# Reordering the pipeline-fill slots of the Mamba phase on the scalar and vector queues, and spreading the z projection differently over a slot

A Trainium2 kernel in raw Bass, reviewed for correctness before it was run.

## The reference

~~~python
import numpy as np
import jax
import jax.numpy as jnp
def _softmax(x, axis=-1):
    return jax.nn.softmax(x, axis=axis)
def _gelu(x):
    return jax.nn.gelu(x, approximate=True)
def _silu(x):
    return jax.nn.silu(x)
def _sigmoid(x):
    return jax.nn.sigmoid(x)
def _layernorm(x, axis=-1, eps=1e-05):
    m = jnp.mean(x, axis=axis, keepdims=True)
    v = jnp.var(x, axis=axis, keepdims=True)
    return (x - m) / jnp.sqrt(v + eps)
def _scatter_add(tgt, idx, src, axis=0):
    return tgt.at[idx].add(src)
def _segment_sum(src, seg, n):
    return jax.ops.segment_sum(src, seg, n)
kernel_name = 'mk_sandwich_d1_jaxref_r4_6f7819'
def setup_inputs(seed: int=0):
    np.random.seed(seed)
    _w = jnp.asarray
    def _L0_attn_setup():
        import jax, jax.numpy as jnp
        import numpy as np
        from jax import lax
        D_MODEL = 256
        D_STATE = 16
        D_CONV = 4
        EXPAND = 2
        D_INNER = EXPAND * D_MODEL
        DT_RANK = (D_MODEL + 15) // 16
        LN_EPS = 1e-05
        def _mamba_block(x, ln_g, ln_b, W_in, conv_w, conv_b, W_xproj, W_dt, b_dt, A_log, D, W_out):
            B, L, _ = x.shape
            mu = jnp.mean(x, axis=-1, keepdims=True)
            var = jnp.var(x, axis=-1, keepdims=True)
            h = (x - mu) * lax.rsqrt(var + LN_EPS) * ln_g + ln_b
            xz = jnp.einsum('bld,de->ble', h, W_in)
            u, z = jnp.split(xz, 2, axis=-1)
            u_t = jnp.transpose(u, (0, 2, 1))
            u_t = lax.conv_general_dilated(u_t, conv_w, window_strides=(1,), padding=[(D_CONV - 1, 0)], feature_group_count=D_INNER, dimension_numbers=('NCH', 'OIH', 'NCH'))
            u_t = u_t + conv_b[None, :, None]
            u = jax.nn.silu(jnp.transpose(u_t, (0, 2, 1)))
            x_dbl = jnp.einsum('bld,de->ble', u, W_xproj)
            dt, Bm, Cm = jnp.split(x_dbl, [DT_RANK, DT_RANK + D_STATE], axis=-1)
            dt = jax.nn.softplus(jnp.einsum('blr,rd->bld', dt, W_dt) + b_dt)
            A = -jnp.exp(A_log)
            dA = jnp.exp(jnp.einsum('bld,dn->bldn', dt, A))
            dBu = jnp.einsum('bld,bln->bldn', dt * u, Bm)
            def step(hc, inp):
                dA_t, dBu_t, C_t = inp
                hc = dA_t * hc + dBu_t
                y_t = jnp.einsum('bdn,bn->bd', hc, C_t)
                return (hc, y_t)
            h0 = jnp.zeros((B, D_INNER, D_STATE), x.dtype)
            xs = (jnp.transpose(dA, (1, 0, 2, 3)), jnp.transpose(dBu, (1, 0, 2, 3)), jnp.transpose(Cm, (1, 0, 2)))
            _, ys = lax.scan(step, h0, xs)
            y = jnp.transpose(ys, (1, 0, 2)) + u * D
            y = y * jax.nn.silu(z)
            out = jnp.einsum('bld,dm->blm', y, W_out)
            return x + out
        key = jax.random.key(seed)
        ks = jax.random.split(key, 12)
        s = 0.02
        x = jax.random.normal(ks[0], (2, 512, D_MODEL), dtype=jnp.float32)
        params = {'x': x, 'ln_g': jnp.ones((D_MODEL,), jnp.float32), 'ln_b': jnp.zeros((D_MODEL,), jnp.float32), 'W_in': jax.random.normal(ks[1], (D_MODEL, 2 * D_INNER), jnp.float32) * s, 'conv_w': jax.random.normal(ks[2], (D_INNER, 1, D_CONV), jnp.float32) * 0.2, 'conv_b': jnp.zeros((D_INNER,), jnp.float32), 'W_xproj': jax.random.normal(ks[3], (D_INNER, DT_RANK + 2 * D_STATE), jnp.float32) * s, 'W_dt': jax.random.normal(ks[4], (DT_RANK, D_INNER), jnp.float32) * 0.1, 'b_dt': jax.random.normal(ks[5], (D_INNER,), jnp.float32) * 0.1, 'A_log': jnp.log(jnp.tile(jnp.arange(1.0, D_STATE + 1.0, dtype=jnp.float32), (D_INNER, 1))), 'D': jnp.ones((D_INNER,), jnp.float32), 'W_out': jax.random.normal(ks[6], (D_INNER, D_MODEL), jnp.float32) * s}
        return params
    _L0_attn_in = _L0_attn_setup()
    def _L0_ffn_setup():
        import jax, jax.numpy as jnp
        import numpy as np
        SWIGLU_ALPHA = 1.702
        SWIGLU_LIMIT = 7.0
        TOP_K = 4
        key = jax.random.key(seed)
        k = jax.random.split(key, 5)
        B, S, D, E, I = (2, 256, 256, 8, 512)
        return {'hidden_states': jax.random.normal(k[0], (B, S, D), dtype=jnp.float32), 'router_weight': jax.random.normal(k[1], (E, D), dtype=jnp.float32) * 0.02, 'router_bias': jnp.zeros((E,), dtype=jnp.float32), 'gate_up_proj': jax.random.normal(k[2], (E, 2 * I, D), dtype=jnp.float32) * 0.02, 'gate_up_proj_bias': jnp.zeros((E, 2 * I), dtype=jnp.float32), 'down_proj': jax.random.normal(k[3], (E, D, I), dtype=jnp.float32) * 0.02, 'down_proj_bias': jnp.zeros((E, D), dtype=jnp.float32)}
    _L0_ffn_in = _L0_ffn_setup()
    _d = {'L0_attn_x': _L0_attn_in['x'], 'L0_attn_ln_g': _L0_attn_in['ln_g'], 'L0_attn_ln_b': _L0_attn_in['ln_b'], 'L0_attn_W_in': _L0_attn_in['W_in'], 'L0_attn_conv_w': _L0_attn_in['conv_w'], 'L0_attn_conv_b': _L0_attn_in['conv_b'], 'L0_attn_W_xproj': _L0_attn_in['W_xproj'], 'L0_attn_W_dt': _L0_attn_in['W_dt'], 'L0_attn_b_dt': _L0_attn_in['b_dt'], 'L0_attn_A_log': _L0_attn_in['A_log'], 'L0_attn_D': _L0_attn_in['D'], 'L0_attn_W_out': _L0_attn_in['W_out'], 'L0_ffn_router_weight': _L0_ffn_in['router_weight'], 'L0_ffn_router_bias': _L0_ffn_in['router_bias'], 'L0_ffn_gate_up_proj': _L0_ffn_in['gate_up_proj'], 'L0_ffn_gate_up_proj_bias': _L0_ffn_in['gate_up_proj_bias'], 'L0_ffn_down_proj': _L0_ffn_in['down_proj'], 'L0_ffn_down_proj_bias': _L0_ffn_in['down_proj_bias']}
    _x0 = _d['L0_attn_x']
    _d['L0_attn_x'] = jax.random.normal(jax.random.fold_in(jax.random.key(seed), 1), (2, 4096, 256), dtype=_x0.dtype)
    del _x0
    return _d
def reference(L0_attn_x, L0_attn_ln_g, L0_attn_ln_b, L0_attn_W_in, L0_attn_conv_w, L0_attn_conv_b, L0_attn_W_xproj, L0_attn_W_dt, L0_attn_b_dt, L0_attn_A_log, L0_attn_D, L0_attn_W_out, L0_ffn_router_weight, L0_ffn_router_bias, L0_ffn_gate_up_proj, L0_ffn_gate_up_proj_bias, L0_ffn_down_proj, L0_ffn_down_proj_bias):
    def _L0_attn_ref(x, ln_g, ln_b, W_in, conv_w, conv_b, W_xproj, W_dt, b_dt, A_log, D, W_out):
        import jax, jax.numpy as jnp
        import numpy as np
        from jax import lax
        D_MODEL = 256
        D_STATE = 16
        D_CONV = 4
        EXPAND = 2
        D_INNER = EXPAND * D_MODEL
        DT_RANK = (D_MODEL + 15) // 16
        LN_EPS = 1e-05
        def _mamba_block(x, ln_g, ln_b, W_in, conv_w, conv_b, W_xproj, W_dt, b_dt, A_log, D, W_out):
            B, L, _ = x.shape
            mu = jnp.mean(x, axis=-1, keepdims=True)
            var = jnp.var(x, axis=-1, keepdims=True)
            h = (x - mu) * lax.rsqrt(var + LN_EPS) * ln_g + ln_b
            xz = jnp.einsum('bld,de->ble', h, W_in)
            u, z = jnp.split(xz, 2, axis=-1)
            u_t = jnp.transpose(u, (0, 2, 1))
            u_t = lax.conv_general_dilated(u_t, conv_w, window_strides=(1,), padding=[(D_CONV - 1, 0)], feature_group_count=D_INNER, dimension_numbers=('NCH', 'OIH', 'NCH'))
            u_t = u_t + conv_b[None, :, None]
            u = jax.nn.silu(jnp.transpose(u_t, (0, 2, 1)))
            x_dbl = jnp.einsum('bld,de->ble', u, W_xproj)
            dt, Bm, Cm = jnp.split(x_dbl, [DT_RANK, DT_RANK + D_STATE], axis=-1)
            dt = jax.nn.softplus(jnp.einsum('blr,rd->bld', dt, W_dt) + b_dt)
            A = -jnp.exp(A_log)
            dA = jnp.exp(jnp.einsum('bld,dn->bldn', dt, A))
            dBu = jnp.einsum('bld,bln->bldn', dt * u, Bm)
            def step(hc, inp):
                dA_t, dBu_t, C_t = inp
                hc = dA_t * hc + dBu_t
                y_t = jnp.einsum('bdn,bn->bd', hc, C_t)
                return (hc, y_t)
            h0 = jnp.zeros((B, D_INNER, D_STATE), x.dtype)
            xs = (jnp.transpose(dA, (1, 0, 2, 3)), jnp.transpose(dBu, (1, 0, 2, 3)), jnp.transpose(Cm, (1, 0, 2)))
            _, ys = lax.scan(step, h0, xs)
            y = jnp.transpose(ys, (1, 0, 2)) + u * D
            y = y * jax.nn.silu(z)
            out = jnp.einsum('bld,dm->blm', y, W_out)
            return x + out
        return _mamba_block(x, ln_g, ln_b, W_in, conv_w, conv_b, W_xproj, W_dt, b_dt, A_log, D, W_out)
    def _L0_ffn_ref(hidden_states, router_weight, router_bias, gate_up_proj, gate_up_proj_bias, down_proj, down_proj_bias):
        import jax, jax.numpy as jnp
        import numpy as np
        SWIGLU_ALPHA = 1.702
        SWIGLU_LIMIT = 7.0
        TOP_K = 4
        B, S, D = hidden_states.shape
        E = router_weight.shape[0]
        x = hidden_states.reshape(-1, D)
        N = x.shape[0]
        logits = x @ router_weight.T + router_bias
        topk_logits, topk_idx = jax.lax.top_k(logits, TOP_K)
        topk_w = jax.nn.softmax(topk_logits.astype(jnp.float32), axis=-1)
        combine = jnp.zeros((N, E), dtype=jnp.float32)
        combine = combine.at[jnp.arange(N)[:, None], topk_idx].set(topk_w)
        gate_up = jnp.einsum('nd,ejd->nej', x, gate_up_proj) + gate_up_proj_bias
        gate, up = jnp.split(gate_up, 2, axis=-1)
        gate = jnp.minimum(gate, SWIGLU_LIMIT)
        up = jnp.clip(up, -SWIGLU_LIMIT, SWIGLU_LIMIT)
        act = (up + 1.0) * gate * jax.nn.sigmoid(SWIGLU_ALPHA * gate)
        out = jnp.einsum('nei,edi->ned', act, down_proj) + down_proj_bias
        y = jnp.einsum('ned,ne->nd', out, combine.astype(out.dtype))
        return y.reshape(B, S, D)
    x = L0_attn_x
    x = x + _layernorm(_L0_attn_ref(_layernorm(x, axis=-1), L0_attn_ln_g, L0_attn_ln_b, L0_attn_W_in, L0_attn_conv_w, L0_attn_conv_b, L0_attn_W_xproj, L0_attn_W_dt, L0_attn_b_dt, L0_attn_A_log, L0_attn_D, L0_attn_W_out), axis=-1)
    x = x + _layernorm(_L0_ffn_ref(_layernorm(x, axis=-1), L0_ffn_router_weight, L0_ffn_router_bias, L0_ffn_gate_up_proj, L0_ffn_gate_up_proj_bias, L0_ffn_down_proj, L0_ffn_down_proj_bias), axis=-1)
    return x
_drawn_inputs = setup_inputs
def setup_inputs(seed=0):
    import zlib
    import numpy as np
    out = dict(_drawn_inputs(seed))
    spreads = {'L0_attn_ln_g': (1.0, 0.6),
     'L0_attn_ln_b': (0.0, 0.8),
     'L0_attn_conv_b': (0.0, 0.515),
     'L0_attn_D': (1.0, 0.6),
     'L0_ffn_router_bias': (0.0, 0.1),
     'L0_ffn_gate_up_proj_bias': (0.0, 0.1),
     'L0_ffn_down_proj_bias': (0.0, 0.1)}
    factors = {'L0_attn_W_in': 3.611,
     'L0_attn_conv_w': 3.792,
     'L0_attn_W_xproj': 8.0,
     'L0_attn_W_dt': 8.0,
     'L0_attn_b_dt': 8.0,
     'L0_attn_A_log': 8.0,
     'L0_attn_W_out': 3.44}
    for name, (base, spread) in spreads.items():
        noise = np.random.default_rng([zlib.crc32(name.encode()), seed]).standard_normal(out[name].shape)
        drawn = base * np.exp(spread * noise) if base else spread * noise
        out[name] = jnp.asarray(drawn.astype(out[name].dtype))
    for name, factor in factors.items():
        out[name] = (out[name] * factor).astype(out[name].dtype)
    return out
~~~

## The kernel before

This version passed the check below.

Parts that the change does not touch are left out, as marked.

~~~python
import concourse.bass as bass
from concourse import mybir
from contextlib import ExitStack
F32 = mybir.dt.float32
F32R = mybir.dt.float32r
I32 = mybir.dt.int32
U32 = mybir.dt.uint32
ALU = mybir.AluOpType
ACT = mybir.ActivationFunctionType
AX = mybir.AxisListType
P = 128
BATCH, L, DM = 2, 4096, 256
TOK = BATCH * L
DI = 2 * DM
NS = 16
RANK = 16
TAPS = 4
KD = DM // P
KJ = DI // P
XD = RANK + 2 * NS
NB = TOK // P
CB = 8
CT = CB * P
NQ = NB // CB * NS
RB = 2 * CB
RH = RB + 2
RS = 32
EPS = 1e-5
E, TOPK, FF = 8, 4, 512
KF = FF // P
UT = 512
UB = UT // P
REGION = TOK + UT
NU = TOK * TOPK // UT + E - 1
RBUF = 4
ROW = DM + 2
LIMIT, ALPHA = 7.0, 1.702
HALO = TAPS - 1
LAG_CONV = 1
LAG_INNER = 2
LAG_SCAN = LAG_INNER + CB
LAG_BACK = LAG_SCAN + CB
LAG_ROUTE = LAG_BACK + 1
class Span:
    def __init__(self, i, lo, hi):
        self.i, self.lo, self.hi = i, lo, hi
    def __add__(self, n):
        return Span(self.i + n if n else self.i, self.lo + n, self.hi + n)
    def times(self, n):
        return Span(self.i * n, self.lo * n, self.hi * n)
# ... lines 51 to 57 left out
def sandwich(nc, t, out, debug):
    ctx = ExitStack()
    with ctx:
        def sb(name, shape, dt=F32):
            return ctx.enter_context(nc.sbuf_tensor(name, shape, dt))
        def ps(name, shape, dt=F32):
            return ctx.enter_context(nc.psum_tensor(name, shape, dt))
        def sem(name):
            return ctx.enter_context(nc.semaphore(name))
        scan_b = nc.dram_tensor("scan_b", (NS, TOK), F32, kind="Internal").ap()
        x1_d = out if debug else nc.dram_tensor("x1_d", (TOK, DM), F32, kind="Internal").ap()
        xn_d = nc.dram_tensor("xn_d", (TOK, DM), F32, kind="Internal").ap()
        xs_d = nc.dram_tensor("xs_d", (E * REGION, ROW), F32, kind="Internal").ap()
        y_d = nc.dram_tensor("y_d", (TOK + UT, DM), F32, kind="Internal").ap()
# ... lines 72 to 75 left out
        with ExitStack() as lg:
            if not debug:
                w_gu = lg.enter_context(nc.sbuf_tensor("w_gu", [P, E, KD, 2 * FF], F32))
                w_dn = lg.enter_context(nc.sbuf_tensor("w_dn", [P, E, KF, DM], F32))
                route(nc, ctx, t, xn_d, xs_d, y_d, logits, units, w_gu, w_dn)
                experts(nc, ctx, t, xs_d, y_d, ident, units, w_gu, w_dn)
        if not debug:
            finish(nc, ctx, x1_d, y_d, out)
def mamba(nc, outer, t, scan_b, x1_d, xn_d, logits, ident):
    with ExitStack() as ctx:
        def sb(name, shape, dt=F32):
            return ctx.enter_context(nc.sbuf_tensor(name, shape, dt))
        def ps(name, shape, dt=F32):
            return ctx.enter_context(nc.psum_tensor(name, shape, dt))
# ... lines 90 to 104 left out
        f_agg = sb("f_agg", [P, 2])
        f_ln = sb("f_ln", [P, 4])
        f_rr = sb("f_rr", [P, 1])
        stat = sb("stat", [P, RS, 4])
# ... lines 109 to 142 left out
        names = """loaded consts_dve consts_pool a_exp consts
            sp_carrier dve_carrier pe_carrier x_loaded f_stats f_aggr f_mv f_lnv f_r1 f_v2 f_lnv2 f_r2 f_rr_s f_h0 xT_done hT_done
            up_done up_copied conv_first conv_m conv_a conv_done halo_done
            u_done xd_done xd_copied ct_done c_copied dt_done dtx_done dt_abs dt_exp dt_one dt_rest dt_ln dt_pos dt_ready w_ready
# ... lines 147 to 151 left out
        s = {n: outer.enter_context(nc.semaphore(n)) for n in names}
# ... lines 153 to 156 left out
        def slots(eng, body):
            T = NB
            cuts = [0, LAG_CONV, LAG_INNER, LAG_INNER + 1, LAG_SCAN, LAG_SCAN + 1, LAG_BACK, LAG_ROUTE, LAG_ROUTE + 1, T - 1, T, T + LAG_CONV, T + LAG_INNER,
                    T + LAG_SCAN - 1, T + LAG_SCAN, T + LAG_SCAN + 1, T + LAG_BACK - 1, T + LAG_BACK, T + LAG_ROUTE]
            for lo, hi in zip(cuts, cuts[1:]):
                run = {
                    "front": lo < T,
                    "conv": LAG_CONV <= lo < T + LAG_CONV,
                    "inner": LAG_INNER <= lo < T + LAG_INNER,
                    "scan": LAG_SCAN <= lo < T + LAG_SCAN,
                    "back": LAG_BACK <= lo < T + LAG_BACK,
                    "route": LAG_ROUTE <= lo < T + LAG_ROUTE,
                    "sum0": LAG_SCAN < lo < T + LAG_SCAN + 1,
# ... lines 170 to 181 left out
        def _(eng):
# ... lines 183 to 220 left out
            def body(at, run):
                if run["front"] and at.hi < NB - 1:
                    load_x(at + 1)
                if run["scan"]:
                    if at.lo == LAG_SCAN:
                        load_b(Span(0, 0, 0))
                    load_b((at + -LAG_SCAN).times(2) + 1)
                if run["back"]:
                    load_again(at + -LAG_BACK)
                if run["inner"]:
                    store_b(at + -LAG_INNER)
                if run["scan"] and at.hi < NB + LAG_SCAN - 1:
                    load_b((at + -LAG_SCAN).times(2) + 2)
                if run["back"]:
                    store_back(at + -LAG_BACK)
            slots(eng, body)
# ... lines 237 to 240 left out
        def _(eng):
# ... lines 242 to 249 left out
            def dbu_tile(q, j):
# ... lines 251 to 254 left out
                eng.tensor_tensor(dbu[:, j, :], w_ring[:, j, chunk_cols(q)],
                                  b_rows[:, bass.ds(ring(q, 2), 1), :].rearrange("p a d -> p (a d)"),
                                  ALU.mult).then_inc(s["dbu_done"], 1)
            def conv(b, k):
                if k == 0:
                    wait(eng, s["up_copied"], b, lambda i: i + 1)
# ... lines 261 to 280 left out
            def body(at, run):
                q = (at + -LAG_SCAN).times(2)
                taps = {(0, 2): 0, (0, 3): 1, (1, 0): 2}
                for half in range(2):
                    for j in range(KJ):
                        if run["scan"]:
                            dbu_tile(q + half, j)
                        if run["conv"] and (half, j) in taps:
                            conv(at + -LAG_CONV, taps[half, j])
                            if taps[half, j] == HALO - 1:
                                keep_halo(at + -LAG_CONV)
                        if run["inner"] and (half, j) == (1, 2):
                            dt_times_u(at + -LAG_INNER)
            slots(eng, body)
        @block.scalar
        def _(eng):
# ... lines 297 to 308 left out
            def silus(at, run):
                if run["inner"]:
# ... lines 311 to 315 left out
                    eng.activation(u_blk[:, :, :], conv_acc[:, :, :], ACT.Silu).then_inc(s["u_done"], 1)
                if run["back"]:
                    b = at + -LAG_BACK
                    wait(eng, s["z_done"], b, lambda i: i + 1)
                    wait(eng, s["yg_done"], b, lambda i: i)
                    if run["inner"]:
                        wait(eng, s["udT_done"], at + -LAG_INNER, lambda i: i)
                    else:
                        eng.wait_ge(s["udT_done"], NB)
                    eng.activation(sz[:, :, :].rearrange("p j t -> p (j t)"), p_b[:, :], ACT.Silu).then_inc(s["sz_done"], 1)
            def rstd(src, ready, ln, ln_sem, dst, dst_sem, at, n=1):
                wait(eng, s[ready], at, lambda i: i + 1)
                eng.activation(ln, src, ACT.Ln, bias=keep_eps[:, 0:1]).then_inc(s[ln_sem], 1)
# ... lines 329 to 348 left out
            def softplus_ln(b):
                wait(eng, s["dt_rest"], b, lambda i: i + 1)
                eng.activation(dt_w[:, :, :], dt_w[:, :, :], ACT.Ln).then_inc(s["dt_ln"], 1)
            def h_copy(b):
                wait(eng, s["xT_done"], b, lambda i: i + 1)
                wait(eng, s["z_done"], b, lambda i: i - RH + 1)
# ... lines 355 to 358 left out
            def u_copy(b):
# ... lines 360 to 367 left out
                last.then_inc(s["conv_first"], 1)
            def u_times_d(b, back):
                wait(eng, s["udT_done"], b, lambda i: i)
                if back:
                    wait(eng, s["yg_done"], back, lambda i: i + 1)
                wait(eng, s["u_done"], b, lambda i: i + 1)
                for j in range(KJ):
                    eng.activation(u_d[:, j, :], u_blk[:, j, :], ACT.Copy,
                                   scale=chan[:, 1, j:j + 1]).then_inc(s["ud_done"], 1)
            def y_start(b):
                wait(eng, s["udT_done"], b, lambda i: i + 1)
                wait(eng, s["y_copied"], b, lambda i: i - RB + 1)
                eng.activation(y_acc[:, bass.ds(ring(b, RB), 1), :].rearrange("p a d -> p (a d)"),
                               p_f[:, :], ACT.Copy).then_inc(s["y_init"], 1)
            def y_copy(b):
                wait(eng, s["stt_done"], b, lambda i: (i // CB) * (CB * NS) + (NS - 1) * CB + i % CB + 1)
                wait(eng, s["yT_done"], b, lambda i: i)
                eng.activation(y_blk[:, :], y_acc[:, bass.ds(ring(b, RB), 1), :].rearrange("p a d -> p (a d)"),
                               ACT.Copy).then_inc(s["y_copied"], 1)
            def x2_copy(b):
                wait(eng, s["x2T_done"], b, lambda i: i + 1)
                eng.activation(x2T[:, :, :].rearrange("p k t -> p (k t)"), p_f[:, DM:2 * DM], ACT.Copy).then_inc(s["x2_copied"], 1)
            def stat_col(b, c):
                return stat[:, bass.ds(ring(b, RS), 1), c:c + 1].rearrange("p a c -> p (a c)")
            def body(at, run):
                q = (at + -LAG_SCAN).times(2)
                inner, back, route = at + -LAG_INNER, at + -LAG_BACK, at + -LAG_ROUTE
                scan = run["scan"]
                if scan:
                    exp_da(q, 0)
                silus(at, run)
                if run["inner"] or run["back"]:
                    eng.preload_act_table_set("natural_log_exp_and_others")
                if scan:
                    exp_da(q, 1)
                if run["back"]:
                    y_copy(back)
                if run["conv"]:
                    u_copy(at + -LAG_CONV)
                if scan:
                    exp_da(q, 2)
                if run["inner"]:
                    xd_copy(inner)
                if run["front"]:
                    rstd(stat_col(at, 1), "f_mv", f_ln[:, 0:1], "f_lnv", stat_col(at, 2), "f_r1", at)
                if run["inner"]:
                    c_copy(inner)
                if scan:
                    exp_da(q, 3)
                if run["inner"]:
                    u_times_d(inner, back if run["back"] else None)
                    softplus(inner)
                if scan:
                    exp_da(q + 1, 0)
                if run["front"]:
                    rstd(f_ln[:, 1:2], "f_v2", f_ln[:, 2:3], "f_lnv2", f_ln[:, 3:4], "f_r2", at)
                if run["inner"]:
                    softplus_ln(inner)
                if scan:
                    exp_da(q + 1, 1)
                if run["inner"]:
                    y_start(inner)
                if scan:
                    exp_da(q + 1, 2)
                if run["back"]:
                    rstd(b_mv[:, 1:2], "m_mv", b_r[:, 0:1], "m_ln", b_r[:, 1:2], "m_r", back)
                if scan:
                    exp_da(q + 1, 3)
                if run["front"]:
                    h_copy(at)
                if run["route"]:
                    x2_copy(route)
                if run["back"]:
                    rstd(b_mv[:, 3:4], "n_mv", b_r[:, 2:3], "n_ln", b_r[:, 3:4], "n_r", back)
            slots(eng, body)
        @block.vector
        def _(eng):
            eng.memset(keep_chunk[:, :], 1.0)
            eng.memset(keep_block[:, :], 1.0)
            eng.memset(keep_eps[:, :], EPS)
            eng.memset(ln_one[:, :], 1.0)
            eng.memset(h_last[:, :, :], 0.0).then_inc(s["consts_dve"], 1)
            eng.wait_ge(s["consts_dve"], 1)
            eng.memset(keep_chunk[:, L // CT - 1::L // CT], 0.0).then_inc(s["consts_dve"], 1)
            eng.memset(keep_block[:, L // P - 1:L // P], 0.0).then_inc(s["consts_dve"], 1)
            eng.wait_ge(s["a_exp"], 1)
            eng.tensor_scalar(a_neg[:, :, :], a_neg[:, :, :], -1.0, None, ALU.mult).then_inc(s["consts_dve"], 1)
            def stat_col(b, c, n=1):
                return stat[:, bass.ds(ring(b, RS), 1), c:c + n].rearrange("p a c -> p (a c)")
            def x_of(b):
                return x_in[:, bass.ds(ring(b, 2), 1), :].rearrange("p a d -> p (a d)")
            def front_stats(b):
                wait(eng, s["x_loaded"], b, lambda i: 16 * (i + 1))
                eng.bn_stats(f_st[:, :], x_of(b)).then_inc(s["f_stats"], 1)
            def front_aggr(b):
                wait(eng, s["f_stats"], b, lambda i: i + 1)
                alone(eng, s["dve_carrier"])
                eng.bn_aggr(f_agg[:, :], f_st[:, :]).then_inc(s["f_aggr"], 1)
            def front_keep(b):
                wait(eng, s["f_aggr"], b, lambda i: i + 1)
                eng.tensor_copy(stat_col(b, 0, 2), f_agg[:, :]).then_inc(s["f_mv"], 1)
            def front_var(b):
                wait(eng, s["f_r1"], b, lambda i: i + 1)
                eng.tensor_scalar(f_ln[:, 1:2], stat_col(b, 1), stat_col(b, 2), stat_col(b, 2),
                                  ALU.mult, ALU.mult).then_inc(s["f_v2"], 1)
            def front_norm(b):
                wait(eng, s["f_r2"], b, lambda i: i + 1)
                eng.tensor_tensor(f_rr[:, :], stat_col(b, 2), f_ln[:, 3:4], ALU.mult).then_inc(s["f_rr_s"], 1)
                wait(eng, s["f_rr_s"], b, lambda i: i + 1)
                wait(eng, s["xT_done"], b, lambda i: i)
                eng.tensor_scalar(h0[:, :], x_of(b), stat_col(b, 0), f_rr[:, 0:1],
                                  ALU.subtract, ALU.mult).then_inc(s["f_h0"], 1)
            def dt_bias(b):
                wait(eng, s["dt_done"], b, lambda i: i + 1)
# ... lines 482 to 495 left out
            def dt_keep(b):
                wait(eng, s["dt_pos"], b, lambda i: i + 1)
                eng.scalar_tensor_tensor(out=dt_ring[:, :, ring_cols(b)], in0=dt_x[:, :, :], scalar=ln_one[:, 0:1],
                                         in1=dt_e[:, :, :], op0=ALU.subtract, op1=ALU.subtract)\
                   .then_inc(s["dt_ready"], 1)
            def scan(q, half, j):
                wait(eng, s["da_done"], q, lambda i: KJ * i + j + 1)
                wait(eng, s["dbu_done"], q, lambda i: KJ * i + j + 1)
# ... lines 504 to 526 left out
                wait(eng, s["sz_done"], b, lambda i: i + 1)
                wait(eng, s["o_done"], b, lambda i: i)
                eng.tensor_tensor(ygT[:, :, :].rearrange("p j t -> p (j t)"), p_b[:, :],
                                  sz[:, :, :].rearrange("p j t -> p (j t)"), ALU.mult).then_inc(s["yg_done"], 1)
                wait(eng, s["xa_loaded"], b, lambda i: 16 * (i + 1))
                eng.tensor_scalar(xhat[:, :], x_again[:, :], stat_col(b, 0), stat_col(b, 2),
                                  ALU.subtract, ALU.mult).then_inc(s["xh_done"], 1)
            def mamba_out(b):
                wait(eng, s["o_done"], b, lambda i: i + 1)
                wait(eng, s["xh_done"], b, lambda i: i + 1)
                eng.tensor_tensor(xhat[:, :], p_b[:, 0:DM], xhat[:, :], ALU.add).then_inc(s["mo_done"], 1)
            def m_stats(b):
                wait(eng, s["mo_done"], b, lambda i: i + 1)
                eng.bn_stats(b_st[:, 0:6], xhat[:, :]).then_inc(s["m_stats"], 1)
            def m_aggr(b):
                wait(eng, s["m_stats"], b, lambda i: i + 1)
                alone(eng, s["dve_carrier"])
                eng.bn_aggr(b_mv[:, 0:2], b_st[:, 0:6]).then_inc(s["m_mv"], 1)
            def m_norm(b):
                wait(eng, s["m_r"], b, lambda i: i + 1)
                eng.tensor_scalar(xhat[:, :], xhat[:, :], b_mv[:, 0:1], b_r[:, 1:2],
                                  ALU.subtract, ALU.mult).then_inc(s["x1n_done"], 1)
            def residual(b):
                wait(eng, s["x1n_done"], b, lambda i: i + 1)
                wait(eng, s["x1_stored"], b, lambda i: 16 * i)
                eng.tensor_tensor(x1[:, :], xhat[:, :], x_again[:, :], ALU.add).then_inc(s["x1_done"], 1)
            def n_stats(b):
                wait(eng, s["x1_done"], b, lambda i: i + 1)
                eng.bn_stats(b_st[:, 6:12], x1[:, :]).then_inc(s["n_stats"], 1)
            def n_aggr(b):
                wait(eng, s["n_stats"], b, lambda i: i + 1)
                alone(eng, s["dve_carrier"])
                eng.bn_aggr(b_mv[:, 2:4], b_st[:, 6:12]).then_inc(s["n_mv"], 1)
            def norm2(b):
                wait(eng, s["n_r"], b, lambda i: i + 1)
                wait(eng, s["x2T_done"], b, lambda i: i)
                wait(eng, s["xn_stored"], b, lambda i: 16 * i)
                eng.tensor_scalar(xn[:, :], x1[:, :], b_mv[:, 2:3], b_r[:, 3:4],
                                  ALU.subtract, ALU.mult).then_inc(s["xn_done"], 1)
            def route(b):
                wait(eng, s["lg_done"], b, lambda i: i + 1)
                eng.tensor_tensor(logits[:, bass.ds(b.i, 1), :].rearrange("p a e -> p (a e)"), p_f[:, DM:DM + E],
                                  rbias[:, :], ALU.add).then_inc(s["lg_copied"], 1)
            FRONT = {(1, 0): [front_stats], (2, 0): [front_aggr], (3, 1): [front_keep], (7, 1): [front_var],
                     (10, 0): [front_norm]}
            INNER = {(7, 1): [dt_bias], (9, 0): [dt_rest], (10, 0): [dt_finish], (11, 0): [dt_keep]}
            BACK = {(4, 0): [gate], (11, 0): [mamba_out], (11, 1): [m_stats], (12, 0): [m_aggr], (13, 0): [m_norm],
                    (13, 1): [residual], (14, 0): [n_stats], (15, 0): [n_aggr], (15, 1): [norm2]}
            ROUTE = {(15, 1): [route]}
            def body(at, run):
                inner, back = at + -LAG_INNER, at + -LAG_BACK
                for half in range(2):
                    q = (at + -LAG_SCAN).times(2) + half
                    for g in range(CB):
                        G = half * CB + g
                        if run["sum1" if half else "sum0"]:
                            add_state(q + -1, g)
                        if run["sum1" if half else "sum0"] and g == 0:
                            keep_last(q + -1, 1 - half)
                        for stage, index, steps in (("front", at, FRONT), ("inner", inner, INNER),
                                                    ("back", back, BACK), ("route", at + -LAG_ROUTE, ROUTE)):
                            if run[stage] and (G, 0) in steps:
                                for step in steps[G, 0]:
                                    step(index)
                        if run["scan"] and g % 2:
                            scan(q, half, g // 2)
                        for stage, index, steps in (("front", at, FRONT), ("inner", inner, INNER),
                                                    ("back", back, BACK), ("route", at + -LAG_ROUTE, ROUTE)):
                            if run[stage] and (G, 1) in steps:
                                for step in steps[G, 1]:
                                    step(index)
            slots(eng, body)
        @block.tensor
        def _(eng):
            eng.wait_ge(s["loaded"], 16 * 9)
            eng.wait_ge(s["consts_pool"], 3)
            def turn_states(q, half, g):
                if g == 0:
                    wait(eng, s["scan_done"], q, lambda i: KJ * (i + 1))
                wait(eng, s["stt_done"], q, lambda i: CB * i + g - 1)
                for j in range(KJ):
                    mm = eng.transpose(p_ht[:, g % 2, j * P:(j + 1) * P], h[:, half, j, g * P:(g + 1) * P], ident[:, :])
                mm.then_inc(s["ht_done"], 1)
            def project_z(b, tiles, last):
                wait(eng, s["mo_done"], b, lambda i: i)
                wait(eng, s["hT_done"], b, lambda i: KD * (i + 1))
                for j in tiles:
                    for k in range(KD):
                        mm = eng.matmul(p_b[:, j * P:(j + 1) * P], w_in[:, k, DI + j * P:DI + (j + 1) * P],
                                        hT[:, bass.ds(ring(b, RH), 1), k, :].rearrange("p a t -> p (a t)"),
                                        start=(k == 0), stop=(k == KD - 1))
                if last:
                    mm.then_inc(s["z_done"], 1)
            def turn_x(b, inner, before):
                wait(eng, s["f_h0"], b, lambda i: i + 1)
                if inner:
                    wait(eng, s["y_init"], inner, lambda i: i + 1)
                elif before:
                    wait(eng, s["conv_first"], before, lambda i: i + 1)
                for k in range(KD):
                    mm = eng.transpose(p_f[:, k * P:(k + 1) * P], h0[:, k * P:(k + 1) * P], ident[:, :])
                mm.then_inc(s["xT_done"], 1)
            def project_u(b, tiles, last, routed):
                wait(eng, s["hT_done"], b, lambda i: KD * (i + 1))
                if routed:
                    wait(eng, s["lg_copied"], routed, lambda i: i + 1)
                for j in tiles:
                    for k in range(KD):
                        mm = eng.matmul(p_f[:, j * P:(j + 1) * P], w_in[:, k, j * P:(j + 1) * P],
                                        hT[:, bass.ds(ring(b, RH), 1), k, :].rearrange("p a t -> p (a t)"),
                                        start=(k == 0), stop=(k == KD - 1))
                if last:
                    mm.then_inc(s["up_done"], 1)
            def project_xd(b, after):
                wait(eng, s["u_done"], b, lambda i: i + 1)
                if after:
                    wait(eng, s["conv_first"], after, lambda i: i + 1)
                else:
                    wait(eng, s["y_init"], b, lambda i: i)
                for j in range(KJ):
# ... lines 647 to 655 left out
                    mm = eng.matmul(p_f[:, j * P:(j + 1) * P], w_dt[:, j * P:(j + 1) * P], xd[0:RANK, :],
                                    start=True, stop=True)
                mm.then_inc(s["dt_done"], 1)
            def turn_ud(b):
                wait(eng, s["ud_done"], b, lambda i: KJ * (i + 1))
                wait(eng, s["dtx_done"], b, lambda i: i + 1)
                for j in range(KJ):
                    mm = eng.transpose(p_f[:, j * P:(j + 1) * P], u_d[:, j, :], ident[:, :])
                mm.then_inc(s["udT_done"], 1)
            def turn_y(b):
                wait(eng, s["sz_done"], b, lambda i: i + 1)
                wait(eng, s["y_copied"], b, lambda i: i + 1)
                for j in range(KJ):
                    mm = eng.transpose(p_b[:, j * P:(j + 1) * P], y_blk[:, j * P:(j + 1) * P], ident[:, :])
                mm.then_inc(s["yT_done"], 1)
            def project_out(b, tiles, last):
                wait(eng, s["yg_done"], b, lambda i: i + 1)
                for j in tiles:
                    mm = eng.matmul(p_b[:, 0:DM], ygT[:, j, :], w_out[:, j, :], start=(j == 0), stop=(j == KJ - 1))
                if last:
                    mm.then_inc(s["o_done"], 1)
            def turn_x2(b, inner):
                wait(eng, s["xn_done"], b, lambda i: i + 1)
                wait(eng, s["lg_copied"], b, lambda i: i)
                wait(eng, s["y_init"], inner, lambda i: i + 1)
                for k in range(KD):
                    mm = eng.transpose(p_f[:, DM + k * P:DM + (k + 1) * P], xn[:, k * P:(k + 1) * P], ident[:, :])
                mm.then_inc(s["x2T_done"], 1)
            def route(b):
                wait(eng, s["x2_copied"], b, lambda i: i + 1)
                for k in range(KD):
                    mm = eng.matmul(p_f[:, DM:DM + E], x2T[:, k, :], w_r[:, k, :], start=(k == 0), stop=(k == KD - 1))
                mm.then_inc(s["lg_done"], 1)
            def body(at, run):
                conv, inner, back, rt = at + -LAG_CONV, at + -LAG_INNER, at + -LAG_BACK, at + -LAG_ROUTE
                for half in range(2):
                    q = (at + -LAG_SCAN).times(2) + half
                    for g in range(CB):
                        G = half * CB + g
                        if run["sum1" if half else "sum0"]:
                            turn_states(q + -1, 1 - half, g)
                        if run["back"] and at.lo == LAG_BACK and G == 0:
                            project_z(back, range(KJ), True)
                        if run["conv"]:
                            routed = rt + -1 if rt.lo > 0 else None
                            if G in (0, 1):
                                project_u(conv, (G,), False, routed)
                            if G == 2:
                                project_u(conv, (2, 3), True, routed)
                        if run["inner"]:
                            if G == 4:
                                project_xd(inner, conv if run["conv"] else None)
                            if G == 5:
                                turn_c(inner)
                            if G == 6:
                                project_dt(inner)
                            if G == 11:
                                turn_ud(inner)
                        if run["route"]:
                            if G == 13:
                                turn_x2(rt, inner if run["inner"] else Span(NB - 1, NB - 1, NB - 1))
                        if run["front"] and G == 13:
                            turn_x(at, inner if run["inner"] else None, conv if run["conv"] else None)
                        if run["route"]:
                            if G == 15:
                                route(rt)
                        if run["back"]:
                            if G == 3:
                                turn_y(back)
                            if 7 <= G < 7 + KJ:
                                project_out(back, (G - 7,), G == 6 + KJ)
                            if at.hi < NB - 1 + LAG_BACK:
                                if G in (12, 14):
                                    project_z(back + 1, (G // 2 - 6,), False)
                                if G == 15:
                                    project_z(back + 1, (2, 3), True)
            slots(eng, body)
def route(nc, outer, t, xn_d, xs_d, y_d, logits, units, w_gu, w_dn):
    with ExitStack() as ctx:
        def sb(name, shape, dt=F32):
            return ctx.enter_context(nc.sbuf_tensor(name, shape, dt))
        p_rank = ctx.enter_context(nc.psum_tensor("p_rank", [P, NB, E], F32))
        p_total = ctx.enter_context(nc.psum_tensor("p_total", [P, NB, E], F32))
        left = sb("left", [P, NB, E])
        best = sb("best", [P, TOPK, NB])
        choice = sb("choice", [P, TOPK, NB])
        top = sb("top", [P, NB, TOPK])
        top_sum = sb("top_sum", [P, NB])
        is_k = sb("is_k", [P, TOPK, NB, E])
        taken = sb("taken", [P, NB, E])
        below = sb("below", [P, P])
        ones = sb("ones", [P, P])
        expert_i = sb("expert_i", [P, E])
        expert_neg = sb("expert_neg", [P, E])
        size_i = sb("size_i", [P, TOK // UT])
        unit_i = sb("unit_i", [P, NU])
        same_e = sb("same_e", [P, E, NB])
        total = sb("total", [P, E, NB])
        upto = sb("upto", [P, E, NB])
        rank = sb("rank", [P, E, NB])
        base = sb("base", [P, E, NB])
        region = sb("region", [P, E])
        spare = sb("spare", [P, 2, NU])
        place_in = sb("place_in", [P, NB, TOPK], I32)
        hit = sb("hit", [P, NB, E])
        place_f = sb("place_f", [P, TOPK, NB])
        over = sb("over", [P, E, TOK // UT])
        n_units = sb("n_units", [P, E])
        unit_end = sb("unit_end", [P, E])
        last_unit = sb("last_unit", [P, 1])
        skip = sb("skip", [P, E])
        past = sb("past", [P, NU, E])
        past_skip = sb("past_skip", [P, NU, E])
        unit_f = sb("unit_f", [P, 3, NU])
        tail_f = sb("tail_f", [P, E])
        tail = sb("tail", [P, E], I32)
        extra = sb("extra", [P, NB, TOPK, 2])
        token_i = sb("token_i", [P, NB])
        zeros = sb("zeros", [P, UB, ROW])
        rows = sb("rows", [P, RBUF, TOPK, ROW])
# ... lines 776 to 778 left out
        s = {n: outer.enter_context(nc.semaphore(n)) for n in names}
# ... lines 780 to 941 left out
def experts(nc, outer, t, xs_d, y_d, ident, units, w_gu, w_dn):
    with ExitStack() as ctx:
        def sb(name, shape, dt=F32):
            return ctx.enter_context(nc.sbuf_tensor(name, shape, dt))
# ... lines 946 to 961 left out
        p_x = ctx.enter_context(nc.psum_tensor("p_x", [P, KD, UT], F32))
        p_g = ctx.enter_context(nc.psum_tensor("p_g", [P, 2, UT], F32))
        p_u = ctx.enter_context(nc.psum_tensor("p_u", [P, 2, UT], F32))
        p_o = ctx.enter_context(nc.psum_tensor("p_o", [P, 2, UT], F32))
# ... lines 966 to 968 left out
        s = {n: outer.enter_context(nc.semaphore(n)) for n in names}
        block = ctx.enter_context(nc.Block())
        def steps(eng, body):
            def run_of(lo):
                return {"prep": lo < NU, "mid": 1 <= lo < NU + 1, "down": 2 <= lo < NU + 2, "added": 3 <= lo}
# ... lines 974 to 985 left out
        def _(eng):
# ... lines 987 to 1000 left out
            def body(at, par, run):
                if run["prep"] and at.hi < NU - 1:
                    load(at + 1, 1 - par)
            steps(eng, body)
        @block.tensor
        def _(eng):
# ... lines 1007 to 1042 left out
            def body(at, par, run):
                for m in range(KF):
                    if run["mid"]:
                        gate_up(at + -1, m, 1 - par)
                    if run["prep"] and m == 0:
                        turn(at, par)
                if run["down"]:
                    for tb in range(UB):
                        down(at + -2, tb, par)
            steps(eng, body)
        @block.scalar
        def _(eng):
# ... lines 1055 to 1094 left out
            def body(at, par, run):
# ... lines 1096 to 1109 left out
                if run["mid"]:
                    for m in range(1, KF):
                        up_copy(mid, m, e_mid)
                        silu(mid, m)
                        act_high(mid, m - 1, 1 - par)
                        if m == 1 and run["prep"]:
                            x_high(at, par)
                    act_high(mid, KF - 1, 1 - par)
                elif run["prep"]:
                    x_high(at, par)
                if run["down"]:
                    set_tokens(down)
            steps(eng, body)
        @block.vector
        def _(eng):
# ... lines 1125 to 1154 left out
            def body(at, par, run):
# ... lines 1156 to 1170 left out
                if run["down"]:
                    result(down, 2, e_down)
                    result(down, 3, e_down)
            steps(eng, body)
        @block.gpsimd
        def _(eng):
# ... lines 1177 to 1197 left out
            def body(at, par, run):
# ... lines 1199 to 1213 left out
                if run["mid"]:
                    act_low(mid, 2, 1 - par)
                    act_low(mid, 3, 1 - par)
            steps(eng, body)
            eng.wait_ge(s["y_added"], 16 * UB * NU)
def finish(nc, outer, x1_d, y_d, out):
    with ExitStack() as ctx:
        def sb(name, shape, dt=F32):
            return ctx.enter_context(nc.sbuf_tensor(name, shape, dt))
# ... lines 1223 to 1226 left out
        mv = sb("mv", [P, 2, UB, 2])
        rstd = sb("rstd", [P, 2, UB])
        c_eps = sb("c_eps", [P, 1])
        names = "c_const c_carrier c_carrier_sp y_loaded x1_loaded c_stats c_mv c_ln c_rstd c_norm c_done out_stored".split()
        s = {n: outer.enter_context(nc.semaphore(n)) for n in names}
        block = ctx.enter_context(nc.Block())
        GROUPS = TOK // UT
# ... lines 1234 to 1266 left out
        def _(eng):
            eng.preload_act_table_set("natural_log_exp_and_others")
            eng.wait_ge(s["c_const"], 1)
            def body(g, half):
                wait(eng, s["c_mv"], g, lambda i: UB * (i + 1))
                wait(eng, s["c_norm"], g, lambda i: i - 1)
                eng.activation(rstd[:, half, :], mv[:, half, :, 1], ACT.Ln, bias=c_eps[:, 0:1]).then_inc(s["c_ln"], 1)
                wait(eng, s["c_ln"], g, lambda i: i + 1)
                eng.activation(rstd[:, half, :], rstd[:, half, :], ACT.Exp, scale=-0.5).then_inc(s["c_rstd"], 1)
            groups(eng, body)
        @block.vector
        def _(eng):
# ... lines 1279 to 1288 left out
            def end(g, half):
                wait(eng, s["c_rstd"], g, lambda i: i + 1)
                for tb in range(UB):
                    mm = eng.tensor_scalar(y[:, half, tb, :], y[:, half, tb, :], mv[:, half, tb, 0:1],
                                           rstd[:, half, tb:tb + 1], ALU.subtract, ALU.mult)
                mm.then_inc(s["c_norm"], 1)
                wait(eng, s["c_norm"], g, lambda i: i + 1)
# ... lines 1296 to 1304 left out
DEBUG = False
def kernel(**inputs):
# ... lines 1307 to 1309 left out
    from concourse.bass_utils import run_bass_kernel_spmd as _run
    a = {k[3:] if k.startswith("L0_") else k: _np.asarray(v) for k, v in inputs.items()}
    def tiles(w):
        return w.reshape(-1, 128, w.shape[-1]).transpose(1, 0, 2)
# ... lines 1314 to 1325 left out
    }
    nc = _bacc.Bacc("TRN2", target_bir_lowering=False, num_devices=1,
                    dynamic_dma_scratch_size=4096)
    arrays, t = {}, {}
    for name, v in laid.items():
        v = _np.ascontiguousarray(v)
        arrays["in_" + name] = v
        t[name] = nc.dram_tensor("in_" + name, v.shape, _mybir.dt.from_np(v.dtype), kind="ExternalInput").ap()
    out = nc.dram_tensor("out_0", (TOK, DM), F32, kind="ExternalOutput").ap()
# ... lines 1335 to 1338 left out
~~~

## The change

In the slots before the scan starts there is no scan work to hide latency behind, so the change gives these slots their own order. The vector queue runs the front layernorm steps early through `FRONT_ALONE`, and the scalar queue issues `y_start`, the second front `rstd` and `h_copy` ahead of the softplus. Slots with the scan keep their old order on those two queues. On the tensor queue the next block's `project_z` moves to steps 12, 13 and 14, so that it ends one step earlier.

~~~diff
--- before.py
+++ after.py
@@ -415,26 +415,32 @@
                 if scan:
                     exp_da(q, 3)
                 if run["inner"]:
                     u_times_d(inner, back if run["back"] else None)
+                    if not scan:
+                        y_start(inner)
+                if run["front"] and not scan:
+                    rstd(f_ln[:, 1:2], "f_v2", f_ln[:, 2:3], "f_lnv2", f_ln[:, 3:4], "f_r2", at)
+                    h_copy(at)
+                if run["inner"]:
                     softplus(inner)
                 if scan:
                     exp_da(q + 1, 0)
-                if run["front"]:
+                if run["front"] and scan:
                     rstd(f_ln[:, 1:2], "f_v2", f_ln[:, 2:3], "f_lnv2", f_ln[:, 3:4], "f_r2", at)
                 if run["inner"]:
                     softplus_ln(inner)
                 if scan:
                     exp_da(q + 1, 1)
-                if run["inner"]:
+                if run["inner"] and scan:
                     y_start(inner)
                 if scan:
                     exp_da(q + 1, 2)
                 if run["back"]:
                     rstd(b_mv[:, 1:2], "m_mv", b_r[:, 0:1], "m_ln", b_r[:, 1:2], "m_r", back)
                 if scan:
                     exp_da(q + 1, 3)
-                if run["front"]:
+                if run["front"] and scan:
                     h_copy(at)
                 if run["route"]:
                     x2_copy(route)
                 if run["back"]:
@@ -568,8 +574,9 @@
                 eng.tensor_tensor(logits[:, bass.ds(b.i, 1), :].rearrange("p a e -> p (a e)"), p_f[:, DM:DM + E],
                                   rbias[:, :], ALU.add).then_inc(s["lg_copied"], 1)
             FRONT = {(1, 0): [front_stats], (2, 0): [front_aggr], (3, 1): [front_keep], (7, 1): [front_var],
                      (10, 0): [front_norm]}
+            FRONT_ALONE = {(0, 0): [front_stats, front_aggr, front_keep], (2, 0): [front_var], (4, 0): [front_norm]}
             INNER = {(7, 1): [dt_bias], (9, 0): [dt_rest], (10, 0): [dt_finish], (11, 0): [dt_keep]}
             BACK = {(4, 0): [gate], (11, 0): [mamba_out], (11, 1): [m_stats], (12, 0): [m_aggr], (13, 0): [m_norm],
                     (13, 1): [residual], (14, 0): [n_stats], (15, 0): [n_aggr], (15, 1): [norm2]}
             ROUTE = {(15, 1): [route]}
@@ -582,16 +589,16 @@
                         if run["sum1" if half else "sum0"]:
                             add_state(q + -1, g)
                         if run["sum1" if half else "sum0"] and g == 0:
                             keep_last(q + -1, 1 - half)
-                        for stage, index, steps in (("front", at, FRONT), ("inner", inner, INNER),
+                        for stage, index, steps in (("front", at, FRONT if run["scan"] else FRONT_ALONE), ("inner", inner, INNER),
                                                     ("back", back, BACK), ("route", at + -LAG_ROUTE, ROUTE)):
                             if run[stage] and (G, 0) in steps:
                                 for step in steps[G, 0]:
                                     step(index)
                         if run["scan"] and g % 2:
                             scan(q, half, g // 2)
-                        for stage, index, steps in (("front", at, FRONT), ("inner", inner, INNER),
+                        for stage, index, steps in (("front", at, FRONT if run["scan"] else FRONT_ALONE), ("inner", inner, INNER),
                                                     ("back", back, BACK), ("route", at + -LAG_ROUTE, ROUTE)):
                             if run[stage] and (G, 1) in steps:
                                 for step in steps[G, 1]:
                                     step(index)
@@ -697,10 +704,12 @@
                         if run["back"] and at.lo == LAG_BACK and G == 0:
                             project_z(back, range(KJ), True)
                         if run["conv"]:
                             routed = rt + -1 if rt.lo > 0 else None
-                            if G in (0, 1):
-                                project_u(conv, (G,), False, routed)
+                            if G == 0:
+                                project_u(conv, (0,), False, routed)
+                            if G == 1:
+                                project_u(conv, (1,), False, routed)
                             if G == 2:
                                 project_u(conv, (2, 3), True, routed)
                         if run["inner"]:
                             if G == 4:
@@ -721,14 +730,16 @@
                                 route(rt)
                         if run["back"]:
                             if G == 3:
                                 turn_y(back)
-                            if 7 <= G < 7 + KJ:
-                                project_out(back, (G - 7,), G == 6 + KJ)
+                            if G in (7, 8, 9, 10):
+                                project_out(back, ((7, 8, 9, 10).index(G),), G == 10)
                             if at.hi < NB - 1 + LAG_BACK:
-                                if G in (12, 14):
-                                    project_z(back + 1, (G // 2 - 6,), False)
-                                if G == 15:
+                                if G == 12:
+                                    project_z(back + 1, (0,), False)
+                                if G == 13:
+                                    project_z(back + 1, (1,), False)
+                                if G == 14:
                                     project_z(back + 1, (2, 3), True)
             slots(eng, body)
 def route(nc, outer, t, xn_d, xs_d, y_d, logits, units, w_gu, w_dn):
     with ExitStack() as ctx:
~~~

## The check

The check is the build for the chip, then a run in the instruction-level simulator with its race detector on. The run must end, and the outputs must be finite and agree with the reference within bounds. The ways it can end:

A. it passes
B. a data race: two accesses to the same memory (SBUF, PSUM or DRAM) that nothing orders, a PSUM bank conflict among them
C. a semaphore race: a wait that different increments can meet, or an increment or clear that is not ordered with a wait and can change what the wait sees
D. deadlock or hang: instructions wait on each other for ever, whether the build finds the cycle, the simulator stops, or the run times out
E. NaN or inf turns up in an output or on the way
F. wrong values: finite, but they differ from the reference by more than the check allows
G. a read of memory that was never written or still holds another tile's data, or an access out of bounds
H. the build refuses the kernel: no space, an operand or instruction that the hardware rules do not allow, or a check of the builder such as low-precision accumulation
I. the chip stops the program with an error

## The review, before the run

**Which slots change.** `run["scan"]` holds for 10 <= lo < NB + 10. Front and inner work without the scan therefore exists only in slots 0 to 9. Inner work starts at slot 2 (`LAG_INNER = 2`), so slots 2 to 9 hold front, conv and inner together.

**Slots 0 and 1.**
- Slot 0 has no inner work. Vector runs stats, aggr, keep, then `front_var` on `f_r1` and `front_norm` on `f_r2`. Scalar supplies both without a detour, `turn_x` waits only for `f_h0`, and `h_copy` waits for `xT_done`. This closes.
- Slot 1 adds `project_u(0)` and `u_copy(0)`. `turn_x(1)` waits for `conv_first`, which scalar raises before both `rstd` calls. This closes.

**Slot 2, inner = 0, front = 2.** This is the place that deserves the least trust, because three queues now wait on one another in a new order.
- Scalar now issues `u_times_d(0)`, `y_start(0)`, `rstd(... "f_r2")`, `h_copy(2)`, `softplus(0)`. `y_start(0)` begins with `wait(eng, s["udT_done"], b, lambda i: i + 1)`, so it needs `udT_done` >= 1.
- `udT_done` comes only from tensor's `turn_ud(0)` at G 11. It waits for `ud_done` >= 4, which `u_times_d` supplies, and for `wait(eng, s["dtx_done"], b, lambda i: i + 1)`, that is `dtx_done` >= 1.
- `dtx_done` says that the dt product in `p_f` has been consumed. The visible consumer is vector's `dt_bias`, which waits for `dt_done` and stands at (7, 1) in `INNER`. Its increment is in lines not shown.
- Vector reaches (7, 1) only after (4, 0), which now holds `front_norm`. That step begins with `wait(eng, s["f_r2"], b, lambda i: i + 1)`, so it needs `f_r2` >= 3.
- Slots 0 and 1 have raised `f_r2` to 2. The third increment is scalar's second `rstd` of slot 2, which is queued behind `y_start(0)`.

The cycle is: `y_start(0)` -> `udT_done` -> `turn_ud(0)` -> `dtx_done` -> `dt_bias(0)` -> behind `front_norm(2)` -> `f_r2` -> behind `y_start(0)`. Each engine issues its stream in order, so no member can overtake another. The Trainium skill's page "Debugging Trainium Hangs" names an unsatisfiable set of semaphore waits as a cause of hangs.

**Does the hidden code offer a way out?** GpSimd cannot read PSUM, so only vector or scalar can have consumed `p_f`. If scalar's `softplus` raised `dtx_done`, it too now stands behind `y_start`, and the wait still could not be met.

**Why the old order closed.** Vector ran `dt_bias` at (7, 1) before `front_norm` at (10, 0). Scalar ran `softplus` and the `f_r2` pair before `y_start`. Nothing ahead of `dt_bias` depended on `y_start`.

**Other points checked.**
- `f_ln` columns: scalar rewrites column 3 only after the next `f_v2`, which vector raises after the preceding `front_norm` has read it. Safe.
- `stat` has 32 slots and is indexed by block as before. `f_agg` is written by `front_aggr` and read by `front_keep` behind `f_aggr`. Safe.
- `h0` is rewritten only after `xT_done` for the previous block. Safe.
- `p_f`: `turn_x` still waits for `y_init` of the inner block. The order is right; it just cannot be reached.
- `project_z` at 12, 13, 14: each call waits for `mo_done` of the previous block. `mamba_out` stands at (11, 0) and needs only `o_done` from G 10 and `xh_done`. All four tiles are still covered, and `z_done` rises once. Safe.
- `project_u` and `project_out` issue the same calls as before, only spelled out. Safe.
- Slots with the scan keep their order on scalar and vector. The slots after NB + 10 have neither front nor inner work, so the new branches do nothing there.
- Shapes, dtypes, arithmetic and allocation do not change.

Chances: A 3%, B 1%, C 1%, D 93%, E 0.3%, F 0.7%, G 0.4%, H 0.4%, I 0.2%.

Forecast: D

## The result

The version deadlocked.

~~~text
DeadlockException: Deadlock detected!
simulate(): machine quiescent with 23 timeline(s) still parked — deadlock:
  core 0 I-1154: parked on SemWait { wait: SyncWait { sync_type: semaphore, id: 141, ant_name: Some("dt_ready"), wait_mode: sem_ge_imm, wait_value: Some(1), wait_reg: None }, receive_overhead_ns: 8 }
  core 0 I-2345: parked on SemWait { wait: SyncWait { sync_type: semaphore, id: 144, ant_name: Some("udT_done"), wait_mode: sem_ge_imm, wait_value: Some(1), wait_reg: None }, receive_overhead_ns: 8 }
  core 0 I-2347: parked on DeviceAcquire { device: Engine { engine: Activation, component: WAIT_STAGE }, role: OTHER, parts: DeviceParts { mask: 65535, mode: 0 } }
  core 0 I-2349: parked on DeviceAcquire { device: Engine { engine: Activation, component: WAIT_STAGE }, role: OTHER, parts: DeviceParts { mask: 65535, mode: 0 } }
  core 0 I-2351: parked on DeviceAcquire { device: Engine { engine: Activation, component: WAIT_STAGE }, role: OTHER, parts: DeviceParts { mask: 65535, mode: 0 } }
  core 0 I-2352: parked on DeviceAcquire { device: Engine { engine: Activation, component: WAIT_STAGE }, role: OTHER, parts: DeviceParts { mask: 65535, mode: 0 } }
  core 0 I-2354: parked on DeviceAcquire { device: Engine { engine: Activation, component: WAIT_STAGE }, role: OTHER, parts: DeviceParts { mask: 65535, mode: 0 } }
  core 0 I-2356: parked on DeviceAcquire { device: Engine { engine: Activation, component: WAIT_STAGE }, role: OTHER, parts: DeviceParts { mask: 65535, mode: 0 } }
  core 0 I-2358: parked on DeviceAcquire { device: Engine { engine: Activation, component: WAIT_STAGE }, role: OTHER, parts: DeviceParts { mask: 65535, mode: 0 } }
  core 0 I-2360: parked on DeviceAcquire { device: Engine { engine: Activation, component: WAIT_STAGE }, role: OTHER, parts: DeviceParts { mask: 65535, mode: 0 } }
  core 0 I-4686: parked on SemWait { wait: SyncWait { sync_type: semaphore, id: 116, ant_name: Some("f_r2"), wait_mode: sem_ge_imm, wait_value: Some(3), wait_reg: None }, receive_overhead_ns: 7 }
  core 0 I-4688: parked on DeviceAcquire { device: Engine { engine: DVE, component: WAIT_STAGE }, role: OTHER, parts: DeviceParts { mask: 65535, mode: 0 } }
  core 0 I-9431: parked on DeviceAcquire { device: Engine { engine: PE, component: WAIT_STAGE }, role: OTHER, parts: DeviceParts { mask: 65535, mode: 0 } }
  core 0 I-9431: parked on SemWait { wait: SyncWait { sync_type: semaphore, id: 134, ant_name: Some("dtx_done"), wait_mode: sem_ge_imm, wait_value: Some(1), wait_reg: None }, receive_overhead_ns: 29 }
[cut]
~~~

## The repair

A later version passed the same check. Against the failing version:

~~~diff
--- before.py
+++ after.py
@@ -408,24 +408,25 @@
                     exp_da(q, 2)
                 if run["inner"]:
                     xd_copy(inner)
                 if run["front"]:
                     rstd(stat_col(at, 1), "f_mv", f_ln[:, 0:1], "f_lnv", stat_col(at, 2), "f_r1", at)
                 if run["inner"]:
                     c_copy(inner)
                 if scan:
                     exp_da(q, 3)
+                if run["front"] and not scan:
+                    rstd(f_ln[:, 1:2], "f_v2", f_ln[:, 2:3], "f_lnv2", f_ln[:, 3:4], "f_r2", at)
                 if run["inner"]:
                     u_times_d(inner, back if run["back"] else None)
                     if not scan:
                         y_start(inner)
                 if run["front"] and not scan:
-                    rstd(f_ln[:, 1:2], "f_v2", f_ln[:, 2:3], "f_lnv2", f_ln[:, 3:4], "f_r2", at)
                     h_copy(at)
                 if run["inner"]:
                     softplus(inner)
                 if scan:
                     exp_da(q + 1, 0)
                 if run["front"] and scan:
                     rstd(f_ln[:, 1:2], "f_v2", f_ln[:, 2:3], "f_lnv2", f_ln[:, 3:4], "f_r2", at)
                 if run["inner"]:
                     softplus_ln(inner)
~~~

## Which parts matter

Each of these was run through the same check:

- only the part of the repair at lines 417 to 417 (from `if run["inner"]:`) of the failing version: failed with a data race ("RaceCondition: Single-core race (core 0) / WRITE(f_ln) without proper synchronization with prior op READ(f_ln) which is Activation instruction #6, but this WRITE is only synchronized with Activation instructions through #5. / Prior Instruction I-2299 : ACT Activation wait:S[f_lnv2]>=1 out=[dt.float32@f_ln_set+3:[[4, 128], [1, 1]]] in=[dt.float32@f_ln_set+2:[[4, 128], [1, 1]], 0, -0.5, 0] func=ActivationFunctionType.Exp  update:S[f_r2]++1")
- only the part of the repair at lines 422 to 422 (from `rstd(f_ln[:, 1:2], "f_v2", f_ln[:, 2:3], "f_lnv2", f_ln[:, 3:4], "f_r2`) of the failing version: deadlocked, as before

## Why

The fault is a cycle of in-order queues in slot 2, the first slot where inner work (block 0) meets front work (block 2). Two edits of the change form it together.

- **Scalar.** The new order is `u_times_d(inner, ...)`, then `y_start(inner)`, then the second `rstd` that raises `f_r2`, then `h_copy(at)`. `y_start(0)` begins with `wait(eng, s["udT_done"], b, lambda i: i + 1)`, so it waits for 1. The third `f_r2` increment stands behind it.
- **Vector.** `FRONT_ALONE` puts `front_norm` at (4, 0), and `INNER` keeps `dt_bias` at (7, 1). `front_norm(2)` waits for `f_r2` >= 3. Slots 0 and 1 gave two increments, so vector stops there, ahead of `dt_bias(0)`.
- **Tensor.** `turn_ud(0)` at G 11 is the only visible source of `udT_done`. Ahead of its transposes it waits for `dtx_done` >= 1, which has not arrived.

So `y_start(0)` waits for `turn_ud(0)`, and `turn_ud(0)` for `dtx_done`. That increment depends on vector work behind `front_norm(2)`, and `front_norm(2)` waits for an `rstd` behind `y_start(0)`.

The message shows the same values: `udT_done` at 1, `f_r2` at 3, `dtx_done` at 1. Further Activation and DVE instructions are parked behind them at WAIT_STAGE, and PE's I-9431 is listed both there and on the `dtx_done` wait. The wait for `dt_ready` >= 1 is downstream: `dt_keep` raises it at (11, 0), also behind `front_norm(2)`.

The repair moves the second `rstd` of the non-scan slots ahead of `u_times_d` and `y_start`. Its input `f_v2` comes from `front_var` at (2, 0), whose own wait is for `f_r1`, and scalar raises that earlier in the slot. So `f_r2` reaches 3, `front_norm(2)` passes and vector reaches `dt_bias(0)`. Then `turn_ud(0)` and `y_start(0)` follow. `turn_x(2)` at G 13 then finds `f_h0` and `y_init`, and `h_copy(2)` can run. This cures the fault: it reverses the order that closed the cycle and removes no wait.

The runs of parts show that it is a move, and both halves are needed.

- **Insertion alone** leaves two copies of the `rstd`, and the check stopped at a race on `f_ln`. The prior instruction is an Exp that waits for `f_lnv2` >= 1, which by `i + 1` belongs to block 0 in slot 0. It reads column 2, and the duplicate's Ln writes column 2 again with its `f_v2` wait already met. The printed text does not name the writing instruction, but this reading fits. That report concerns slot 0, so the run says nothing about the cycle of slot 2.
- **Deletion alone** leaves no second `rstd` in the non-scan slots. By the code `front_norm(0)` would then wait for an `f_r2` that nothing in these slots raises, while scalar stops at `h_copy(0)`, which needs `turn_x(0)` and so `front_norm(0)`. That run deadlocked too, on this reading for a different reason; its message is not printed.

The `project_z` steps at 12, 13 and 14 and the respelled `project_u` and `project_out` have nothing to do with it. The repair leaves them alone, and the later version passed with them.

Not settled: the line that raises `dtx_done` is left out of the print. Whether either edit would hang without the other was not run, and it depends on waits in the lines left out of `softplus` and `dt_rest`.

## On a chip

The fault would hang a chip as well, because the waits are real semaphore waits, and each instruction that would satisfy one of them waits on, or stands behind, another of them. The Trainium skill's page "TensorE: Matmul & The Clock Gate" says that the scalar and vector queues are strict FIFO, and its page "Debugging Trainium Hangs" lists unsatisfiable semaphore waits as a cause of hangs. No run on a chip is shown.

## The review in hindsight

The review was right, and it named the cycle that the tool reported, down to `f_r2` at 3 and `udT_done` and `dtx_done` at 1.

The deciding step was to treat slot 2 apart from slots 0 and 1. It counted two `f_r2` increments from those slots and asked what stood ahead of the third on scalar's queue. It then placed `dt_bias` at (7, 1) behind the moved `front_norm` at (4, 0) on vector.

It also met the gap in the print. The line that raises `dtx_done` is left out, so the review argued that only vector or scalar can have read `p_f`, and that neither could raise it in time. The parked `dtx_done` wait bears this out. No flaw that matters.

## What to carry to other kernels

When steps are reordered on several in-order queues, write out each queue for every slot in which a further pipeline stage joins the ones already running, and follow every wait back to the instruction that raises it. Slots 0 and 1 closed here, and the hang came where inner work first joined front work. Moving a consumer earlier on one queue requires its producer to stand ahead of every wait that depends on work behind that consumer. A move has two halves: here the insertion alone raced and the deletion alone deadlocked.
